# A change to a kernel

A Trainium2 kernel in raw Bass. Each change is traced through the code before it is run; then its result is given, and at the end why.

## The inputs

The reference program's inputs, by name, type and shape:

~~~text
x: float32 [64, 32, 256]
ctx_1024: float32 [64, 257, 256]
mask_Bx1xSxS2_bf0: bool [64, 1, 32, 257]
L0_xattn_q_w: float32 [256, 256]
L0_xattn_q_b: float32 [256]
L0_xattn_k_w: float32 [256, 256]
L0_xattn_k_b: float32 [256]
L0_xattn_v_w: float32 [256, 256]
L0_xattn_v_b: float32 [256]
L0_xattn_o_w: float32 [256, 256]
L0_xattn_o_b: float32 [256]
L0_attn_Wq: float32 [256, 256]
L0_attn_bq: float32 [256]
L0_attn_Wk: float32 [256, 256]
L0_attn_bk: float32 [256]
L0_attn_Wv: float32 [256, 256]
L0_attn_bv: float32 [256]
L0_attn_Wo: float32 [256, 256]
L0_attn_bo: float32 [256]
L0_ffn_weight: float8_e4m3fn [256, 256]
L0_ffn_weight_scale: float32 []
L0_ffn_bias: float32 [256]
L1_xattn_w_q: float32 [256, 256]
L1_xattn_b_q: float32 [256]
L1_xattn_w_k: float32 [256, 256]
L1_xattn_b_k: float32 [256]
L1_xattn_w_v: float32 [256, 256]
L1_xattn_b_v: float32 [256]
L1_xattn_w_o: float32 [256, 256]
L1_xattn_b_o: float32 [256]
L1_attn_gate_w1: float32 [256, 64]
L1_attn_gate_b1: float32 [64]
L1_attn_gate_w2: float32 [64, 32]
L1_attn_gate_b2: float32 [32]
L1_attn_U_w: float32 [256, 32]
L1_attn_V_w: float32 [256, 32]
L1_attn_conv_w: float32 [256, 3]
L1_attn_out_w: float32 [32, 256]
L1_attn_out_b: float32 [256]
L1_ffn_router_w: float32 [256, 8]
L1_ffn_router_b: float32 [8]
L1_ffn_sw1: float32 [256, 512]
L1_ffn_sb1: float32 [512]
L1_ffn_sw2: float32 [512, 256]
L1_ffn_sb2: float32 [256]
L1_ffn_rw1: float32 [8, 256, 512]
L1_ffn_rb1: float32 [8, 512]
L1_ffn_rw2: float32 [8, 512, 256]
L1_ffn_rb2: float32 [8, 256]
~~~

## The kernel

This version passes the check below. Parts that the changes do not touch are left out, as marked.

~~~python
from contextlib import ExitStack
import numpy as np
import concourse.bass as bass
from concourse import mybir
F32 = mybir.dt.float32
F32R = mybir.dt.float32r
BF16 = mybir.dt.bfloat16
I32 = mybir.dt.int32
U8 = mybir.dt.uint8
FP8 = mybir.dt.float8e4
ALU = mybir.AluOpType
ACT = mybir.ActivationFunctionType
AX = mybir.AxisListType
B, S, D = 64, 32, 256
SK = 257
SP = SK + SK % 2
P = 128
NT = B * S // P
BT = P // S
H, DH = 16, 16
G = H // BT
L = BT
LAST = 32 + 2 * G
KC = D // P
U = 4
R, GH = 32, 64
E, HID = 8, 512
HM = HID // P
TG = 4
TOP = 2
SLOTS = (TOP * B * S + E * (P - 1)) // P
SB = 4
EPS = 1e-5
MASKED = -1e30
CAUSAL = -1e9
def build(nc, a):
    with ExitStack() as ctx:
        def sb(name, shape, dt=F32):
            return ctx.enter_context(nc.sbuf_tensor(name, shape, dt))
        def sem(name):
            return ctx.enter_context(nc.semaphore(name))
        x1_weights = ctx.enter_context(ExitStack())
        def x1_sb(name, shape, dt=F32):
            return x1_weights.enter_context(nc.sbuf_tensor(name, shape, dt, side="right"))
        class Scratch(ExitStack):
            def __call__(self, name, shape, dt=F32):
                return self.enter_context(nc.sbuf_tensor(name, shape, dt))
        psum = ctx.enter_context(nc.psum_tensor("psum", [P, 8, 512], F32))
# ... lines 49 to 52 left out
        ident = sb("ident", [P, P])
# ... lines 54 to 70 left out
        def link(dve, ins, n=1):
            ins.then_inc(chain, 1)
            chained[0] += 1
            dve.wait_ge(chain, chained[0])
# ... lines 75 to 89 left out
        def dve_rstd(dve, n):
            dve.wait_ge(sqrt_ready, layers.index(n) + 1)
            r, s = ln_rstd[:, :], ln_tmp[:, 1, :]
            link(dve, nc.vector.reciprocal(r, ln_tmp[:, 0, :]))
            link(dve, nc.vector.scalar_tensor_tensor(out=s, in0=ln_mv[:, :, 1], scalar=eps[:, 0:1], in1=r,
                                                     op0=ALU.add, op1=ALU.mult))
            link(dve, nc.vector.tensor_tensor(s, s, r, ALU.mult))
            link(dve, nc.vector.tensor_scalar(s, s, -0.5, 1.5, ALU.mult, ALU.add))
            ins = nc.vector.tensor_tensor(r, r, s, ALU.mult)
            ins.then_inc(rstd_ready, 1)
            dve.wait_ge(rstd_ready, layers.index(n) + 1)
        def dve_normalise(t, out):
            return nc.vector.tensor_scalar(out, x[:, t, :], ln_mv[:, t, 0:1], ln_rstd[:, bass.ds(t, 1)],
                                           ALU.subtract, ALU.mult)
# ... lines 104 to 112 left out
        sm = {s: sem(f"small_{s}") for s in (
            "norm_ready", "xT_done", "xT_ready", "biased", "qk_done", "v_done", "v_ready", "rope_parts", "rope_ready", "qkT_done",
            "kbd_ready", "qT_ready", "scores_done", "max_ready", "shifted", "exp_ready", "sum_ready", "rinv_ready", "p_scaled",
            "pT_ready", "pv_done", "heads_ready", "oT_done", "oT_ready", "out_done", "x_biased", "x_updated", "stats_ready")}
# ... lines 117 to 126 left out
        def bank(u, k):
            return psum[:, 2 * u + k, :]
# ... lines 129 to 295 left out
                    nc.vector.tensor_tensor(qk, bank(u, 1), c.b_qk[:], ALU.add).then_inc(sm["biased"], 1)
# ... lines 297 to 308 left out
                    nc.vector.tensor_tensor(qk, cs3, sn3, ALU.add).then_inc(sm["rope_ready"], 1)
# ... lines 310 to 327 left out
                    nc.vector.tensor_reduce(top, sc, AX.X, ALU.max).then_inc(sm["max_ready"], 1)
# ... lines 329 to 380 left out
        ROUNDS = NT // U
# ... lines 382 to 503 left out
        J = BT * G
# ... lines 505 to 570 left out
        ORDER = [(0, "k0", 1, 0), (1, "k1", 1, 0), (2, "plT", 1, -1), (3, "v", 1, 0),
# ... lines 572 to 574 left out
        PIECES = len(ORDER)
        LEAD = 13
        HJ = J // 2
        STACK = 2 * 32 + HJ
        def kv_bank(n):
            return psum[:, n % 2, :]
        def place(kind, b=0):
            return next(n for n, (_, k, bb, _) in enumerate(ORDER) if (k, bb) == (kind, b))
        def kv_count(n, t):
            return PIECES // 2 * (t + 1) + n // 2 - (LEAD // 2 - n % 2)
        def kv_free(eng, n, t):
            eng.wait_ge(x1[f"kv{n % 2}_free"], kv_count(n, t))
        def kv_done(eng, n, t):
            eng.wait_ge(x1[f"kv{n % 2}_done"], kv_count(n, t))
        def kv_taken(eng, n, t):
            eng.wait_ge(x1[f"kv{n % 2}_free"], kv_count(n, t) + 1)
# ... lines 591 to 601 left out
        def parts(v, w):
            return ((v[0], w[0]), (v[0], w[1]), (v[1], w[0]))
# ... lines 604 to 737 left out
            def tile(t, par, before, own, after):
                there = {-1: before, 0: own, 1: after}
                for s in range(J):
                    if after:
                        if s in (3, 4):
                            context_high(act, t + 1, 1 - par, s - 3)
                        if s == 7:
                            mask(act, t + 1, 1 - par)
                        if s == 11:
                            hold(act, x1["qbd_ready"], 2 * (t + 1))
                            if not before:
                                act.wait_ge(x1["q_swapped"], NT // U)
                            queries_high(act, t + 1)
                    if own:
                        act.wait_ge(x1["max_ready"], J * t + s + 1)
                        nc.scalar.activation(x1_p[:, s, :], psum[:, 2 + s % 2, 0:SK], ACT.Exp, bias=x1_nmax[:, s:s + 1],
                                             accum_out=x1_sum[:, s:s + 1]).then_inc(x1["exp_ready"], 1)
                    for n, (at, _, _, whose) in enumerate(ORDER):
                        if at == s and there[whose]:
                            take(n, t)
# ... lines 758 to 805 left out
            def tile(t, par, before, own, after):
                there = {-1: before, 0: own, 1: after}
                for s in range(J):
                    if own:
                        dve.wait_ge(x1["scores_done"], J * t + s + 1)
                        nc.vector.tensor_reduce(x1_nmax[:, s:s + 1], psum[:, 2 + s % 2, 0:SK], AX.X, ALU.max,
                                                negate=True).then_inc(x1["max_ready"], 1)
                    if before if s < 2 else own:
                        dve.wait_ge(x1["pT_done"], J * t + s - 1)
                        if s >= 4 or before:
                            dve.wait_ge(x1["pv_done"], J * t + s - 3)
                        nc.vector.tensor_copy(x1_pT[:, s % 2, :, :].rearrange("p c n -> p (c n)"),
                                              psum[:, 4 + s % 2, 0:D]).then_inc(x1["pT_ready"], 1)
                    for n, (at, _, _, whose) in enumerate(ORDER):
                        if at == s - 1 and there[whose]:
                            take(n, t)
                    if s == 0 and own:
                        take(place("vl"), t - 1)
                    if s == 3 and before:
                        dve.wait_ge(x1["exp_ready"], J * t)
                        inverse(1, 2 * t - 1)
                    if s == 4 and before:
                        heads(1, 2 * t - 1)
                    if s == 11 and own:
                        dve.wait_ge(x1["exp_ready"], J * t + HJ)
                        inverse(0, 2 * t)
                    if s == 12 and own:
                        heads(0, 2 * t)
                    if s == 15 and before:
                        n = place("out")
                        hold(dve, x1[f"kv{n % 2}_free"], kv_count(n, t) + 1)
                        nc.vector.bn_stats(bn_out[:, bass.ds(t - 1, 1), :].rearrange("p o c -> p (o c)"),
                                           x[:, bass.ds(t - 1, 1), :].rearrange("p o c -> p (o c)")).then_inc(x1["stats_ready"], 1)
# ... lines 839 to 874 left out
            def tile(t, par, before, own, after):
                if after:
                    if before:
                        pool.wait_ge(x1["scores_done"], J * t)
                    x1_context(pool, t + 1, 1 - par)
                if own:
                    if before:
                        pool.wait_ge(x1["last_done"], 2 * t)
                    kv_taken(pool, place("vl"), t - 1)
                    shape = [STACK, 2, G, 64]
                    for h in range(2):
                        ins = nc.gpsimd.tensor_tensor(
                            x1_vlbd[:, h].rearrange("p (b g) d -> p b g d", b=2),
                            x1_vls[:, h * D:(h + 1) * D].rearrange("p (g d) -> p g d", g=G).unsqueeze(1).broadcast_to(shape),
                            row_pick[:].rearrange("p (b g) -> p b g", b=2).unsqueeze(3).broadcast_to(shape), ALU.mult)
                    ins.then_inc(x1["vlbd_ready"], 1)
                if after:
                    queries(t + 1)
                    for h in range(2):
                        pool.wait_ge(x1["scores_done"], J * t + HJ * (h + 1))
                        spread(t + 1, h)
# ... lines 896 to 908 left out
        def turned(u):
            return psum[:, 5 + 2 * (u // 2), (u % 2) * D:(u % 2 + 1) * D]
# ... lines 911 to 948 left out
            def turn(i):
                for u in range(U):
                    pe.wait_ge(mx["norm_ready"], U * i + u + 1)
                    for k in range(KC):
                        mm = nc.tensor.transpose(turned(u)[:, k * P:(k + 1) * P], sm_xn[:, u, k * P:(k + 1) * P], ident[:])
                    mm.then_inc(mx["xT_done"], 1)
# ... lines 955 to 1002 left out
        me_rb = sb("me_rb", [P, E])
        me_before = sb("me_before", [P, E, E])
        me = {s: sem(f"moe1_{s}") for s in (
            "weights_loaded", "experts_loaded", "lT_done", "lT_ready", "logits_done", "logits_read", "exp_ready", "sel_ready", "counted",
            "slots_ready", "expert_ready", "rows_written", "stored", "mixed")}
        used = {"norm_ready": "norm_ready", "xT_done": "qT_done", "xT_ready": "qT_ready", "up_done": "exponent_ready", "h_ready": "magic_ready", "down_done": "out_done", "acc_ready": "x_updated", "x_biased": "x_biased", "s_biased": "scaled", "s_h_ready": "q_ready", "s_up_done": "amax_ready", "hT_done": "added", "hT_ready": "stats_ready"}
        me.update({s: f8[was] for s, was in used.items()})
        later = {"sT_done": "xT_done", "sT_ready": "xT_ready", "y_done": "out_done", "y_ready": "x_updated"}
        me.update({s: mx[was] for s, was in later.items()})
        def ready(eng, name, n):
            eng.wait_ge(me[name], (NT if name in used or name in later else 0) + n)
        row_loaded = [sem(f"moe1_row_loaded{u}") for u in range(SB)]
        y_stored = [sem(f"moe1_y_stored{u}") for u in range(SB)]
        y_gathered = [sem(f"moe1_y_gathered{gr}") for gr in range(NT // TG)]
        me_rows = nc.dram_tensor("moe1_rows", (SLOTS * P, D), F32).ap()
        me_outs = nc.dram_tensor("moe1_outs", (SLOTS * P, D), F32).ap()
        NG = NT // TG
        PAIRS = U // 2
        def turned_tokens(i, v):
            return psum[:, PAIRS * (i % 2) + v, :]
        def logits():
            return psum[:, 7, 0:NT * E].rearrange("p (t e) -> p t e", t=NT)
        def counts(k):
            return psum[:, 6, k * NT * E:(k + 1) * NT * E]
        def moe_prep_vector(dve):
            dve.wait_ge(me["weights_loaded"], 16 * 11)
            dve_rstd(dve, "moe1")
            for t in range(NT):
                dve_normalise(t, me_xn[:, t, :]).then_inc(me["norm_ready"], 1)
        def moe_prep_tensor(pe):
            pe.wait_ge(me["weights_loaded"], 16 * 11)
            def turn(i):
                for v in range(PAIRS):
                    for n in range(2):
                        t = U * i + 2 * v + n
                        ready(pe, "norm_ready", t + 1)
                        for k in range(KC):
                            mm = nc.tensor.transpose(turned_tokens(i, v)[:, (n * KC + k) * P:(n * KC + k + 1) * P],
                                                     me_xn[:, t, k * P:(k + 1) * P], ident[:])
                    mm.then_inc(me["xT_done"], 1)
            turn(0)
            for i in range(NG):
                if i + 1 < NG:
                    turn(i + 1)
                ready(pe, "xT_ready", PAIRS * (i + 1))
                if i >= 2:
                    pe.wait_ge(me["lT_ready"], i - 1)
                for k in range(KC):
                    mm = nc.tensor.matmul(psum[0:E, 4 + i % 2, :], me_rw[:, k, :], me_xT[:, k, i * U * P:(i + 1) * U * P],
                                          start=(k == 0), stop=(k == KC - 1))
                mm.then_inc(me["lT_done"], 1)
            pe.wait_ge(me["lT_ready"], NG)
            for t in range(NT):
                mm = nc.tensor.transpose(psum[:, 7, t * E:(t + 1) * E], me_lT[:, t * P:(t + 1) * P], ident[0:E, 0:E])
            mm.then_inc(me["logits_done"], 1)
        def moe_prep_scalar(act):
            act_sqrt(act, "moe1")
            def turn(i):
                for v in range(PAIRS):
                    n = PAIRS * i + v
                    ready(act, "xT_done", n + 1)
                    nc.scalar.activation(me_xT[:, :, n * 2 * P:(n + 1) * 2 * P].rearrange("p k (u s) -> p k u s", u=2),
                                         turned_tokens(i, v).rearrange("p (u k s) -> p k u s", u=2, k=KC),
                                         ACT.Copy).then_inc(me["xT_ready"], 1)
            turn(0)
            for i in range(NG):
                if i + 1 < NG:
                    turn(i + 1)
                act.wait_ge(me["lT_done"], i + 1)
                nc.scalar.activation(me_lT[:, i * U * P:(i + 1) * U * P], psum[0:E, 4 + i % 2, :], ACT.Copy).then_inc(me["lT_ready"], 1)
            act.wait_ge(me["logits_read"], 1)
            nc.scalar.activation(me_pr[:], me_pr[:], ACT.Exp).then_inc(me["exp_ready"], 1)
        def moe_gates(dve):
            wide = [P, NT, E]
            dve.wait_ge(me["logits_done"], 1)
            link(dve, nc.vector.tensor_tensor(me_pr[:], logits(), me_rb[:].unsqueeze(1).broadcast_to(wide), ALU.add))
            link(dve, nc.vector.tensor_reduce(me_st[:], me_pr[:], AX.X, ALU.max))
            nc.vector.tensor_tensor(me_pr[:], me_pr[:], me_st[:].unsqueeze(2).broadcast_to(wide), ALU.subtract).then_inc(me["logits_read"], 1)
            dve.wait_ge(me["exp_ready"], 1)
            link(dve, nc.vector.tensor_reduce(me_st[:], me_pr[:], AX.X, ALU.add))
            link(dve, nc.vector.reciprocal(me_st[:], me_st[:]))
            link(dve, nc.vector.tensor_tensor(me_pr[:], me_pr[:], me_st[:].unsqueeze(2).broadcast_to(wide), ALU.mult))
            full = [P, NT, E, E]
            mine, other = me_pr[:].unsqueeze(3).broadcast_to(full), me_pr[:].unsqueeze(2).broadcast_to(full)
            link(dve, nc.vector.tensor_tensor(me_cmp, other, mine, ALU.is_equal))
            link(dve, nc.vector.tensor_tensor(me_cmp, me_cmp, me_before[:].unsqueeze(1).broadcast_to(full), ALU.mult))
            link(dve, nc.vector.tensor_tensor(me_cmp2, other, mine, ALU.is_gt))
            link(dve, nc.vector.tensor_tensor(me_cmp, me_cmp, me_cmp2, ALU.add))
            link(dve, nc.vector.tensor_reduce(me_rank[:], me_cmp, AX.X, ALU.add))
            nc.vector.tensor_scalar(me_sel[:].rearrange("p e t -> p t e"), me_rank[:], 2.0, None, ALU.is_lt).then_inc(me["sel_ready"], 1)
            for c in range(TOP):
                link(dve, nc.vector.tensor_scalar(me_pick[:, c], me_rank[:], float(c), None, ALU.is_equal))
        def moe_slots(dve):
            dve.wait_ge(me["counted"], 1)
            wide = [P, E, NT]
            before, count = (counts(k).rearrange("p (e t) -> p e t", e=E) for k in range(2))
            link(dve, nc.vector.tensor_tensor_scan(me_run[:].rearrange("p e t -> p (e t)"), me_keep[:], counts(1), 0.0, ALU.mult, ALU.add))
            link(dve, nc.vector.tensor_scalar(me_whole[:], me_run[:, :, NT - 1], float(P - 1), None, ALU.add))
            link(dve, nc.vector.tensor_scalar(me_whole[:], me_whole[:], B * S * TOP - P, None, ALU.bitwise_and))
            link(dve, nc.vector.tensor_copy(me_size[:], me_whole[:]))
            link(dve, nc.vector.tensor_tensor_scan(me_end[:], me_one[:], me_size[:], 0.0, ALU.mult, ALU.add))
            link(dve, nc.vector.tensor_tensor(me_size[:], me_end[:], me_size[:], ALU.subtract))
            link(dve, nc.vector.tensor_tensor(me_run[:], me_run[:], me_size[:].unsqueeze(2).broadcast_to(wide), ALU.add))
            link(dve, nc.vector.tensor_tensor(me_run[:], me_run[:], count, ALU.subtract))
            link(dve, nc.vector.tensor_tensor(me_run[:], me_run[:], before, ALU.add))
            both = [P, TOP, NT, E]
            link(dve, nc.vector.tensor_tensor(me_prod[:], me_pick[:],
                                              me_run[:].rearrange("p e t -> p t e").unsqueeze(1).broadcast_to(both), ALU.mult))
            link(dve, nc.vector.tensor_reduce(me_slot_f[:], me_prod[:], AX.X, ALU.add))
            nc.vector.tensor_copy(me_slot[:], me_slot_f[:]).then_inc(me["slots_ready"], 1)
            tiles = [1, SLOTS, E]
            link(dve, nc.vector.tensor_tensor(me_past[:], me_end[0:1].unsqueeze(1).broadcast_to(tiles),
                                              me_first[0:1].unsqueeze(2).broadcast_to(tiles), ALU.is_le))
            link(dve, nc.vector.tensor_reduce(me_owner_f[:], me_past[:], AX.X, ALU.add))
            nc.vector.tensor_scalar(me_owner[:], me_owner_f[:], float(E - 1), None, ALU.min).then_inc(me["expert_ready"], 1)
            link(dve, nc.vector.tensor_tensor(me_prod[:], me_pick[:], me_pr[:].unsqueeze(1).broadcast_to(both), ALU.mult))
            link(dve, nc.vector.tensor_reduce(me_gate[:], me_prod[:], AX.X, ALU.add))
        def shared_psum(gr, tau):
            return psum[:, 4 + tau // 2, (tau % 2) * D:(tau % 2) * D + D]
        def shared_tensor(pe, groups):
            def up(gr):
                for m in range(HM):
                    if gr > 0:
                        ready(pe, "h_ready", HM * (gr - 1) + m + 1)
                    for k in range(KC):
                        mm = nc.tensor.matmul(psum[:, m, :], me_ws[:, 0, k * HID + m * P:k * HID + (m + 1) * P],
                                              me_xT[:, k, gr * TG * P:(gr + 1) * TG * P], start=(k == 0), stop=(k == KC - 1))
                    mm.then_inc(me["up_done"], 1)
            def down(gr):
                if gr > 0:
                    ready(pe, "acc_ready", TG * gr)
                for m in range(HM):
                    ready(pe, "h_ready", HM * gr + m + 1)
                    for tau in range(TG):
                        mm = nc.tensor.matmul(shared_psum(gr, tau), me_h[:, gr % 2, m, tau * P:(tau + 1) * P],
                                              me_ws[:, 1, m * D:(m + 1) * D], start=(m == 0 and tau % 2 == 0),
                                              stop=(m == HM - 1), skip_group_check=True)
                mm.then_inc(me["down_done"], 1)
            if groups[0] > 0:
                ready(pe, "s_biased", SLOTS)
                ready(pe, "y_ready", SLOTS)
            up(groups[0])
            up(groups[1])
            for gr in groups:
                if gr == 0:
                    count_tokens(pe)
                down(gr)
                if gr + 2 in groups:
                    up(gr + 2)
        def count_tokens(pe):
            pe.wait_ge(me["sel_ready"], 1)
            for k in range(2):
                mm = nc.tensor.matmul(psum[:, 6, k * NT * E:(k + 1) * NT * E], me_count[:, k, :],
                                      me_sel[:].rearrange("p e t -> p (e t)"), start=(k == 0), stop=(k == 1), skip_group_check=True)
            mm.then_inc(me["counted"], 1)
        def shared_scalar(act, groups):
            for gr in groups:
                for m in range(HM):
                    if gr > 1:
                        ready(act, "down_done", gr - 1)
                    ready(act, "up_done", HM * gr + m + 1)
                    nc.scalar.activation(me_h[:, gr % 2, m, :], psum[:, m, :], ACT.Gelu, bias=me_b1[:, m:m + 1]).then_inc(me["h_ready"], 1)
        def shared_vector(dve, groups):
            for gr in groups:
                ready(dve, "down_done", gr + 1)
                ready(dve, "x_biased", TG * (gr + 1))
                for tau in range(TG):
                    t = TG * gr + tau
                    nc.vector.tensor_tensor(x[:, t, :], shared_psum(gr, tau), x[:, t, :], ALU.add).then_inc(me["acc_ready"], 1)
        def expert_of(eng, i):
            return eng.value_load(me_owner[0:1, i:i + 1], min_val=0, max_val=E - 1)
        def slot_tensor(pe):
            pe.wait_ge(me["expert_ready"], 1)
            pe.wait_ge(me["experts_loaded"], 16 * (E + 2))
            ready(pe, "h_ready", HM * NG // 2)
            ready(pe, "acc_ready", NT // 2)
            def turn(i):
                pe.wait_ge(row_loaded[i % SB], 16 * (i // SB + 1))
                if i >= 2:
                    ready(pe, "sT_ready", i - 1)
                for k in range(KC):
                    mm = nc.tensor.transpose(psum[:, 4 + i % 2, k * P:(k + 1) * P], me_row[:, i % SB, k * P:(k + 1) * P], ident[:])
                mm.then_inc(me["sT_done"], 1)
            turn(0)
            e = expert_of(pe, 0)
# ... lines 1188 to 1215 left out
        def slot_scalar(act):
            def turn(i):
                ready(act, "sT_done", i + 1)
                if i >= 2:
                    ready(act, "s_up_done", i - 1)
                nc.scalar.activation(me_sT[:, i % 2].rearrange("p k s -> p (k s)"), psum[:, 4 + i % 2, 0:D], ACT.Copy).then_inc(me["sT_ready"], 1)
            turn(0)
            for i in range(SLOTS):
                if i + 1 < SLOTS:
                    turn(i + 1)
                ready(act, "s_biased", i + 1)
                if i >= 2:
                    ready(act, "hT_done", i - 1)
                nc.scalar.activation(me_sh[:, i % 2, :], me_sb[:, i % 2, :], ACT.Gelu).then_inc(me["s_h_ready"], 1)
        def slot_vector(dve):
            dve.wait_ge(me["expert_ready"], 1)
            dve.wait_ge(me["experts_loaded"], 16 * (E + 2))
            e = expert_of(dve, 0)
            for i in range(SLOTS + 1):
                if i < SLOTS:
                    ready(dve, "s_up_done", i + 1)
                    if i >= 2:
                        ready(dve, "s_h_ready", i - 1)
                    b = me_eb1[:, bass.ds(e, 1), :].rearrange("p e c -> p (e c)")
                    nc.vector.tensor_tensor(me_sb[:, i % 2, :], psum[:, i % 2, :], b, ALU.add).then_inc(me["s_biased"], 1)
                if i > 0:
                    ready(dve, "y_done", i)
                    if i > SB:
                        dve.wait_ge(y_stored[(i - 1) % SB], 16 * ((i - 1) // SB))
                    b = me_eb2[:, bass.ds(own, 1), :].rearrange("p e c -> p (e c)")
                    nc.vector.tensor_tensor(me_y[:, (i - 1) % SB, :], psum[:, 6 + (i - 1) % 2, 0:D], b, ALU.add).then_inc(me["y_ready"], 1)
                own = e
                if i + 1 < SLOTS:
                    e = expert_of(dve, i + 1)
                if i < SLOTS:
                    ready(dve, "hT_done", i + 1)
                    if i >= 2:
                        ready(dve, "y_done", i - 1)
                    nc.vector.tensor_copy(me_hT[:, i % 2].rearrange("p m s -> p (m s)"), psum[:, 2 + i % 2, :]).then_inc(me["hT_ready"], 1)
        def mix_experts(dve, tokens):
            for t in tokens:
                dve.wait_ge(y_gathered[t // TG], 16 * TOP * TG)
                ready(dve, "acc_ready", t + 1)
                link(dve, nc.vector.scalar_tensor_tensor(out=x[:, t, :], in0=me_got[:, 0, t, :], scalar=me_gate[:, 0, t:t + 1], in1=x[:, t, :],
                                               op0=ALU.mult, op1=ALU.add))
                nc.vector.scalar_tensor_tensor(out=x[:, t, :], in0=me_got[:, 1, t, :], scalar=me_gate[:, 1, t:t + 1], in1=x[:, t, :],
                                               op0=ALU.mult, op1=ALU.add).then_inc(me["mixed"], 1)
        def moe_pool(pool):
            pool.wait_ge(me["weights_loaded"], 16 * 11)
            for t in range(NT):
                ready(pool, "norm_ready", t + 1)
                nc.gpsimd.tensor_tensor(x[:, t, :], x[:, t, :], me_b2[:], ALU.add).then_inc(me["x_biased"], 1)
            pool.wait_ge(me["slots_ready"], 1)
            for t in range(NT):
                for c in range(TOP):
                    nc.gpsimd.indirect_dma_start(me_rows, bass.IndirectOffsetOnAxis(me_slot[:, c, t:t + 1], 0), me_xn[:, t, :],
                                                 None).then_inc(me["rows_written"], 16)
            for u in range(SB):
                pool.wait_ge(y_stored[u], 16 * len(range(u, SLOTS, SB)))
            for t in range(NT):
                for c in range(TOP):
                    nc.gpsimd.indirect_dma_start(me_got[:, c, t, :], None, me_outs,
                                                 bass.IndirectOffsetOnAxis(me_slot[:, c, t:t + 1], 0)).then_inc(y_gathered[t // TG], 16)
        def moe_sync(sp):
            sp.wait_ge(mx["norm_ready"], 1)
            sp.wait_ge(mx["xT_done"], 1)
            sp.wait_ge(mx["xT_ready"], 1)
            sp.wait_ge(mx["x_biased"], 1)
            for dst, src in ((me_keep, "keep"), (me_one, "one"), (me_first, "first"), (me_count, "count")):
                sp.dma_start(dst[:], a[f"moe1_{src}"]).then_inc(me["weights_loaded"], 16)
            for e in range(E):
                sp.dma_start(me_w[:, e], a["moe1_w"][e]).then_inc(me["experts_loaded"], 16)
            for dst, src in ((me_eb1, "eb1"), (me_eb2, "eb2")):
                sp.dma_start(dst[:], a[f"moe1_{src}"]).then_inc(me["experts_loaded"], 16)
            sp.wait_ge(me["rows_written"], 16 * TOP * NT)
            def load(i):
                if i >= SB:
                    ready(sp, "sT_done", i - SB + 1)
                sp.dma_start(me_row[:, i % SB, :], me_rows[i * P:(i + 1) * P, :]).then_inc(row_loaded[i % SB], 16)
            for i in range(SB):
                load(i)
            for i in range(SLOTS):
                if i + SB < SLOTS:
                    load(i + SB)
                ready(sp, "y_ready", i + 1)
                sp.dma_start(me_outs[i * P:(i + 1) * P, :], me_y[:, i % SB, :]).then_inc(y_stored[i % SB], 16)
            for gr in range(NG):
                sp.wait_ge(me["mixed"], TG * (gr + 1))
                sp.dma_start(out_tiles[:, TG * gr:TG * (gr + 1), :], x[:, TG * gr:TG * (gr + 1), :]).then_inc(me["stored"], 16)
            sp.wait_ge(me["stored"], 16 * NG)
        with Scratch() as scratch:
            for c in smalls:
# ... lines 1308 to 1373 left out
        with Scratch() as scratch:
# ... lines 1375 to 1392 left out
            me_size = scratch("me_size", [P, E])
            me_end = scratch("me_end", [P, E])
            me_slot_f = scratch("me_slot_f", [P, TOP, NT])
            me_slot = scratch("me_slot", [P, TOP, NT], mybir.dt.uint32)
            me_gate = scratch("me_gate", [P, TOP, NT])
            me_past = scratch("me_past", [1, SLOTS, E])
            me_owner_f = scratch("me_owner_f", [1, SLOTS])
            me_owner = scratch("me_owner", [1, SLOTS], I32)
            me_row = scratch("me_row", [P, SB, D])
            me_sT = scratch("me_sT", [P, 2, KC, P])
            me_sb = scratch("me_sb", [P, 2, HID])
            me_sh = scratch("me_sh", [P, 2, HID])
            me_hT = scratch("me_hT", [P, 2, HM, P])
            me_y = scratch("me_y", [P, SB, D])
            me_lT = me_h[0:E, 0].rearrange("e m s -> e (m s)")
            me_cmp, me_cmp2 = (v[:].rearrange("p a (t e f) -> p (a t) e f", e=E, f=E) for v in (me_sb, me_sh))
        with Scratch() as scratch:
# ... lines 1410 to 1413 left out
        def _(sp):
# ... lines 1415 to 1433 left out
            for dst, src in ((x1_wq, "wq"), (x1_wk, "wk"), (x1_wv, "wv"), (x1_wo, "wo"), (x1_bq, "bq"), (x1_bk, "bk"),
                             (x1_bv, "bv"), (x1_bo, "bo")):
                sp.dma_start(dst[:], a[f"xattn1_{src}"]).then_inc(x1["weights_loaded"], 16)
            for dst, src in ((mx_w[:], "w"), (mx_b1[:], "b1"), (mx_w2[:], "w2"), (mx_b2[on_u, :], "b2"), (mx_conv[:], "conv"),
                             (mx_wo[on_u, :], "wo"), (mx_bo[:], "bo"), (mx_keep[on_v, :], "keep")):
                sp.dma_start(dst, a[f"mix1_{src}"]).then_inc(mx["weights_loaded"], 16)
            for dst, src in ((me_ws, "ws"), (me_b1, "b1"), (me_b2, "b2"), (me_rw, "rw"), (me_rb, "rb"), (me_before, "before")):
                sp.dma_start(dst[:], a[f"moe1_{src}"]).then_inc(me["weights_loaded"], 16)
            sp.dma_start(me_rows.rearrange("(p n) (k c) -> p (n k) c", p=P, c=P),
                         ident[:].unsqueeze(1).broadcast_to([P, SLOTS * KC, P])).then_inc(me["weights_loaded"], 16)
            sp.dma_start(x1_ctx[:], a["ctx"][0]).then_inc(x1["ctx_loaded"], 16)
            sp.dma_start(x1_mask8[:], a["mask"][0]).then_inc(x1["mask_loaded"], 16)
            with sp.Fori(1, NT) as t:
# ... lines 1447 to 1468 left out
        def _(act):
# ... lines 1470 to 1475 left out
            mix_scalar(act)
            moe_prep_scalar(act)
            nc.scalar.preload_act_table(ACT.Gelu)
            shared_scalar(act, range(NG // 2))
            slot_scalar(act)
            shared_scalar(act, range(NG // 2, NG))
        @block.vector
        def _(dve):
# ... lines 1484 to 1504 left out
            moe_prep_vector(dve)
            moe_gates(dve)
            moe_slots(dve)
            shared_vector(dve, range(NG // 2))
            slot_vector(dve)
            mix_experts(dve, range(0, NT // 2))
            for gr in range(NG // 2, NG):
# ... lines 1512 to 1514 left out
        def _(pool):
            pool.sem_inc(x1["mask_ready"], 1)
            nc.gpsimd.memset(sm_vbd[:], 0.0).then_inc(sm_zeroed, 1)
            pool.wait_ge(consts_loaded, 16 * 8)
            nc.gpsimd.tensor_copy(ident_b[:], ident[:]).then_inc(consts_cast, 1)
# ... lines 1520 to 1530 left out
def layout(inputs):
    f = {k: np.asarray(v) for k, v in inputs.items()}
    out = {}
    rows = lambda w: np.ascontiguousarray(w.reshape(KC, P, -1).transpose(1, 0, 2))
    wide = lambda v: np.ascontiguousarray(np.broadcast_to(v.reshape(1, -1), (P, v.size)))
# ... lines 1536 to 1589 left out
    out["moe1_keep"] = wide(np.tile((np.arange(NT) != 0).astype(np.float32), E))
    out["moe1_one"] = np.ones((P, E), np.float32)
    out["moe1_first"] = wide(P * np.arange(SLOTS, dtype=np.float32))
    out["moe1_count"] = np.stack([np.triu(np.ones((P, P), np.float32), 1), np.ones((P, P), np.float32)], axis=1)
    p = np.arange(P)
    out["ident"] = np.eye(P, dtype=np.float32)
    out["eps"] = np.full((P, 1), EPS, np.float32)
# ... lines 1597 to 1605 left out
    for row in range(3):
# ... lines 1607 to 1611 left out
def kernel(**inputs):
# ... lines 1613 to 1617 left out
    for name, v in arrays.items():
        args[name] = nc.dram_tensor(f"in_{name}", v.shape, mybir.dt.from_np(v.dtype), kind="ExternalInput").ap()
    args["out"] = nc.dram_tensor("out_x", (B * S, D), F32, kind="ExternalOutput").ap()
# ... lines 1621 to 1624 left out
~~~

## The check

Each version is built for the chip and then run in the instruction-level simulator with its race detector on. The run must end, and the outputs must be finite and agree with the reference within bounds. A version can fail by a data race, a semaphore race, a deadlock, NaN or inf, wrong values, a read of memory that it has not written, or a refusal by the build. The simulator fills memory that was never written with NaN and refuses most reads of bytes that still belong to an earlier tile.

## Change 1, to the kernel above

~~~diff
--- before.py
+++ after.py
@@ -1003,19 +1003,20 @@
         me_rb = sb("me_rb", [P, E])
         me_before = sb("me_before", [P, E, E])
         me = {s: sem(f"moe1_{s}") for s in (
-            "weights_loaded", "experts_loaded", "lT_done", "lT_ready", "logits_done", "logits_read", "exp_ready", "sel_ready", "counted",
-            "slots_ready", "expert_ready", "rows_written", "stored", "mixed")}
+            "weights_loaded", "experts_loaded", "lT_done", "lT_ready", "logits_read", "exp_ready", "slots_ready", "rows_written", "stored", "mixed")}
         used = {"norm_ready": "norm_ready", "xT_done": "qT_done", "xT_ready": "qT_ready", "up_done": "exponent_ready", "h_ready": "magic_ready", "down_done": "out_done", "acc_ready": "x_updated", "x_biased": "x_biased", "s_biased": "scaled", "s_h_ready": "q_ready", "s_up_done": "amax_ready", "hT_done": "added", "hT_ready": "stats_ready"}
         me.update({s: f8[was] for s, was in used.items()})
         later = {"sT_done": "xT_done", "sT_ready": "xT_ready", "y_done": "out_done", "y_ready": "x_updated"}
         me.update({s: mx[was] for s, was in later.items()})
+        early = {"low_ready": "xT_done", "high_ready": "xT_ready", "here_ready": "biased", "place_ready": "qk_done", "listed": "v_done", "list_ready": "v_ready", "counted": "rope_ready", "sel_ready": "max_ready", "expert_ready": "exp_ready", "logits_done": "scores_done"}
+        me.update({s: sm[was] for s, was in early.items()})
         def ready(eng, name, n):
-            eng.wait_ge(me[name], (NT if name in used or name in later else 0) + n)
+            eng.wait_ge(me[name], (NT if name in used or name in later else 2 * NT if name in early else 0) + n)
         row_loaded = [sem(f"moe1_row_loaded{u}") for u in range(SB)]
         y_stored = [sem(f"moe1_y_stored{u}") for u in range(SB)]
-        y_gathered = [sem(f"moe1_y_gathered{gr}") for gr in range(NT // TG)]
-        me_rows = nc.dram_tensor("moe1_rows", (SLOTS * P, D), F32).ap()
-        me_outs = nc.dram_tensor("moe1_outs", (SLOTS * P, D), F32).ap()
+        y_loaded = [sem(f"moe1_y_loaded{gr}") for gr in range(NT // TG)]
+        me_rows = nc.dram_tensor("moe1_rows", (NT * P, D), F32).ap()
+        me_outs = nc.dram_tensor("moe1_outs", ((TOP * NT + SLOTS) * P, D), F32).ap()
         NG = NT // TG
         PAIRS = U // 2
         def turned_tokens(i, v):
@@ -1025,12 +1026,12 @@
         def counts(k):
             return psum[:, 6, k * NT * E:(k + 1) * NT * E]
         def moe_prep_vector(dve):
-            dve.wait_ge(me["weights_loaded"], 16 * 11)
+            dve.wait_ge(me["weights_loaded"], 16 * 14)
             dve_rstd(dve, "moe1")
             for t in range(NT):
                 dve_normalise(t, me_xn[:, t, :]).then_inc(me["norm_ready"], 1)
         def moe_prep_tensor(pe):
-            pe.wait_ge(me["weights_loaded"], 16 * 11)
+            pe.wait_ge(me["weights_loaded"], 16 * 14)
             def turn(i):
                 for v in range(PAIRS):
                     for n in range(2):
@@ -1074,7 +1075,7 @@
             nc.scalar.activation(me_pr[:], me_pr[:], ACT.Exp).then_inc(me["exp_ready"], 1)
         def moe_gates(dve):
             wide = [P, NT, E]
-            dve.wait_ge(me["logits_done"], 1)
+            ready(dve, "logits_done", 1)
             link(dve, nc.vector.tensor_tensor(me_pr[:], logits(), me_rb[:].unsqueeze(1).broadcast_to(wide), ALU.add))
             link(dve, nc.vector.tensor_reduce(me_st[:], me_pr[:], AX.X, ALU.max))
             nc.vector.tensor_tensor(me_pr[:], me_pr[:], me_st[:].unsqueeze(2).broadcast_to(wide), ALU.subtract).then_inc(me["logits_read"], 1)
@@ -1093,7 +1094,7 @@
             for c in range(TOP):
                 link(dve, nc.vector.tensor_scalar(me_pick[:, c], me_rank[:], float(c), None, ALU.is_equal))
         def moe_slots(dve):
-            dve.wait_ge(me["counted"], 1)
+            ready(dve, "counted", 1)
             wide = [P, E, NT]
             before, count = (counts(k).rearrange("p (e t) -> p e t", e=E) for k in range(2))
             link(dve, nc.vector.tensor_tensor_scan(me_run[:].rearrange("p e t -> p (e t)"), me_keep[:], counts(1), 0.0, ALU.mult, ALU.add))
@@ -1109,7 +1110,19 @@
             link(dve, nc.vector.tensor_tensor(me_prod[:], me_pick[:],
                                               me_run[:].rearrange("p e t -> p t e").unsqueeze(1).broadcast_to(both), ALU.mult))
             link(dve, nc.vector.tensor_reduce(me_slot_f[:], me_prod[:], AX.X, ALU.add))
-            nc.vector.tensor_copy(me_slot[:], me_slot_f[:]).then_inc(me["slots_ready"], 1)
+            link(dve, nc.vector.tensor_copy(me_slot[:], me_slot_f[:].rearrange("p c t -> p (c t)")))
+            link(dve, nc.vector.tensor_scalar(me_part[:], me_slot[:], P - 1, None, ALU.bitwise_and))
+            nc.vector.tensor_copy(me_low[:], me_part[:]).then_inc(me["low_ready"], 1)
+            ready(dve, "low_ready", 1)
+            link(dve, nc.vector.tensor_tensor(me_high[:], me_slot_f[:].rearrange("p c t -> p (c t)"), me_low[:], ALU.subtract))
+            place = [P, TOP * NT, SLOTS]
+            nc.vector.tensor_tensor(me_at, me_high[:].unsqueeze(2).broadcast_to(place),
+                                    me_first[:].unsqueeze(1).broadcast_to(place), ALU.is_equal).then_inc(me["high_ready"], 1)
+            ready(dve, "high_ready", 1)
+            nc.vector.tensor_tensor(me_place[:, :, 1], me_at, me_tile[:].unsqueeze(2).broadcast_to(place),
+                                    ALU.mult).then_inc(me["place_ready"], 1)
+            for c in range(TOP):
+                tokens_here(c)
             tiles = [1, SLOTS, E]
             link(dve, nc.vector.tensor_tensor(me_past[:], me_end[0:1].unsqueeze(1).broadcast_to(tiles),
                                               me_first[0:1].unsqueeze(2).broadcast_to(tiles), ALU.is_le))
@@ -1117,6 +1130,21 @@
             nc.vector.tensor_scalar(me_owner[:], me_owner_f[:], float(E - 1), None, ALU.min).then_inc(me["expert_ready"], 1)
             link(dve, nc.vector.tensor_tensor(me_prod[:], me_pick[:], me_pr[:].unsqueeze(1).broadcast_to(both), ALU.mult))
             link(dve, nc.vector.tensor_reduce(me_gate[:], me_prod[:], AX.X, ALU.add))
+        def tokens_here(c):
+            here = [P, NT, P]
+            n = slice(c * NT, (c + 1) * NT)
+            nc.vector.tensor_tensor(me_here[:, n, :], me_low[:, n].unsqueeze(2).broadcast_to(here),
+                              me_lane[:].unsqueeze(1).broadcast_to(here), ALU.is_equal).then_inc(me["here_ready"], 1)
+        def moe_list(dve):
+            ready(dve, "listed", 1)
+            row, tile = (psum[:, 7, v * SLOTS:(v + 1) * SLOTS] for v in range(2))
+            link(dve, nc.vector.tensor_scalar(me_full[:], row, 0.0, None, ALU.is_gt))
+            link(dve, nc.vector.tensor_tensor(me_goal_f[:], me_full[:], me_spare[:], ALU.mult))
+            link(dve, nc.vector.tensor_tensor(me_goal_f[:], me_spare[:], me_goal_f[:], ALU.subtract))
+            link(dve, nc.vector.tensor_tensor(me_goal_f[:], me_goal_f[:], me_full[:], ALU.subtract))
+            link(dve, nc.vector.tensor_tensor(me_goal_f[:], me_goal_f[:], row, ALU.add))
+            link(dve, nc.vector.tensor_tensor(me_goal[:], me_goal_f[:], tile, ALU.add))
+            nc.vector.tensor_scalar(me_token[:], me_goal[:], B * S - 1, None, ALU.bitwise_and).then_inc(me["list_ready"], 1)
         def shared_psum(gr, tau):
             return psum[:, 4 + tau // 2, (tau % 2) * D:(tau % 2) * D + D]
         def shared_tensor(pe, groups):
@@ -1142,19 +1170,33 @@
                 ready(pe, "s_biased", SLOTS)
                 ready(pe, "y_ready", SLOTS)
             up(groups[0])
+            if groups[0] == 0:
+                count_tokens(pe)
             up(groups[1])
             for gr in groups:
-                if gr == 0:
-                    count_tokens(pe)
                 down(gr)
                 if gr + 2 in groups:
                     up(gr + 2)
+                elif gr == 0:
+                    list_tokens(pe)
         def count_tokens(pe):
-            pe.wait_ge(me["sel_ready"], 1)
+            ready(pe, "sel_ready", 1)
             for k in range(2):
                 mm = nc.tensor.matmul(psum[:, 6, k * NT * E:(k + 1) * NT * E], me_count[:, k, :],
                                       me_sel[:].rearrange("p e t -> p (e t)"), start=(k == 0), stop=(k == 1), skip_group_check=True)
             mm.then_inc(me["counted"], 1)
+        def list_tokens(pe):
+            ready(pe, "place_ready", 2)
+            for c in range(TOP):
+                ready(pe, "here_ready", c + 1)
+                for t in range(NT):
+                    n = c * NT + t
+                    mm = nc.tensor.matmul(psum[:, 7, 0:2 * SLOTS], me_here[:, n, :], me_place[:, n].rearrange("p v h -> p (v h)"),
+                                          start=(n == 0), stop=(n == TOP * NT - 1))
+            mm.then_inc(me["listed"], 1)
+        def tokens_place(act):
+            ready(act, "high_ready", 1)
+            nc.scalar.activation(me_place[:, :, 0], me_at, ACT.Copy, scale=me_row1[:, 0:1]).then_inc(me["place_ready"], 1)
         def shared_scalar(act, groups):
             for gr in groups:
                 for m in range(HM):
@@ -1172,7 +1214,7 @@
         def expert_of(eng, i):
             return eng.value_load(me_owner[0:1, i:i + 1], min_val=0, max_val=E - 1)
         def slot_tensor(pe):
-            pe.wait_ge(me["expert_ready"], 1)
+            ready(pe, "expert_ready", 1)
             pe.wait_ge(me["experts_loaded"], 16 * (E + 2))
             ready(pe, "h_ready", HM * NG // 2)
             ready(pe, "acc_ready", NT // 2)
@@ -1221,14 +1263,14 @@
                 nc.scalar.activation(me_sT[:, i % 2].rearrange("p k s -> p (k s)"), psum[:, 4 + i % 2, 0:D], ACT.Copy).then_inc(me["sT_ready"], 1)
             turn(0)
             for i in range(SLOTS):
-                if i + 1 < SLOTS:
-                    turn(i + 1)
                 ready(act, "s_biased", i + 1)
                 if i >= 2:
                     ready(act, "hT_done", i - 1)
                 nc.scalar.activation(me_sh[:, i % 2, :], me_sb[:, i % 2, :], ACT.Gelu).then_inc(me["s_h_ready"], 1)
+                if i + 1 < SLOTS:
+                    turn(i + 1)
         def slot_vector(dve):
-            dve.wait_ge(me["expert_ready"], 1)
+            ready(dve, "expert_ready", 1)
             dve.wait_ge(me["experts_loaded"], 16 * (E + 2))
             e = expert_of(dve, 0)
             for i in range(SLOTS + 1):
@@ -1254,51 +1296,55 @@
                     nc.vector.tensor_copy(me_hT[:, i % 2].rearrange("p m s -> p (m s)"), psum[:, 2 + i % 2, :]).then_inc(me["hT_ready"], 1)
         def mix_experts(dve, tokens):
             for t in tokens:
-                dve.wait_ge(y_gathered[t // TG], 16 * TOP * TG)
+                dve.wait_ge(y_loaded[t // TG], 16 * TOP)
                 ready(dve, "acc_ready", t + 1)
                 link(dve, nc.vector.scalar_tensor_tensor(out=x[:, t, :], in0=me_got[:, 0, t, :], scalar=me_gate[:, 0, t:t + 1], in1=x[:, t, :],
                                                op0=ALU.mult, op1=ALU.add))
                 nc.vector.scalar_tensor_tensor(out=x[:, t, :], in0=me_got[:, 1, t, :], scalar=me_gate[:, 1, t:t + 1], in1=x[:, t, :],
                                                op0=ALU.mult, op1=ALU.add).then_inc(me["mixed"], 1)
         def moe_pool(pool):
-            pool.wait_ge(me["weights_loaded"], 16 * 11)
+            pool.wait_ge(me["weights_loaded"], 16 * 14)
             for t in range(NT):
                 ready(pool, "norm_ready", t + 1)
                 nc.gpsimd.tensor_tensor(x[:, t, :], x[:, t, :], me_b2[:], ALU.add).then_inc(me["x_biased"], 1)
-            pool.wait_ge(me["slots_ready"], 1)
-            for t in range(NT):
-                for c in range(TOP):
-                    nc.gpsimd.indirect_dma_start(me_rows, bass.IndirectOffsetOnAxis(me_slot[:, c, t:t + 1], 0), me_xn[:, t, :],
-                                                 None).then_inc(me["rows_written"], 16)
-            for u in range(SB):
-                pool.wait_ge(y_stored[u], 16 * len(range(u, SLOTS, SB)))
-            for t in range(NT):
-                for c in range(TOP):
-                    nc.gpsimd.indirect_dma_start(me_got[:, c, t, :], None, me_outs,
-                                                 bass.IndirectOffsetOnAxis(me_slot[:, c, t:t + 1], 0)).then_inc(y_gathered[t // TG], 16)
+            ready(pool, "list_ready", 1)
+            pool.wait_ge(me["rows_written"], 16 * NG)
+            def gather(i):
+                if i >= SB:
+                    ready(pool, "sT_done", i - SB + 1)
+                nc.gpsimd.indirect_dma_start(me_row[:, i % SB, :], None, me_rows,
+                                             bass.IndirectOffsetOnAxis(me_token[:, i:i + 1], 0)).then_inc(row_loaded[i % SB], 16)
+            for i in range(SB):
+                gather(i)
+            for i in range(SLOTS):
+                if i + SB < SLOTS:
+                    gather(i + SB)
+                ready(pool, "y_ready", i + 1)
+                nc.gpsimd.indirect_dma_start(me_outs, bass.IndirectOffsetOnAxis(me_goal[:, i:i + 1], 0), me_y[:, i % SB, :],
+                                             None).then_inc(y_stored[i % SB], 16)
         def moe_sync(sp):
             sp.wait_ge(mx["norm_ready"], 1)
             sp.wait_ge(mx["xT_done"], 1)
             sp.wait_ge(mx["xT_ready"], 1)
             sp.wait_ge(mx["x_biased"], 1)
-            for dst, src in ((me_keep, "keep"), (me_one, "one"), (me_first, "first"), (me_count, "count")):
+            for dst, src in ((me_keep, "keep"), (me_one, "one"), (me_first, "first"), (me_count, "count"), (me_lane, "lane"),
+                             (me_tile, "tile"), (me_spare, "spare"), (me_row1, "row1")):
                 sp.dma_start(dst[:], a[f"moe1_{src}"]).then_inc(me["weights_loaded"], 16)
             for e in range(E):
                 sp.dma_start(me_w[:, e], a["moe1_w"][e]).then_inc(me["experts_loaded"], 16)
             for dst, src in ((me_eb1, "eb1"), (me_eb2, "eb2")):
                 sp.dma_start(dst[:], a[f"moe1_{src}"]).then_inc(me["experts_loaded"], 16)
-            sp.wait_ge(me["rows_written"], 16 * TOP * NT)
-            def load(i):
-                if i >= SB:
-                    ready(sp, "sT_done", i - SB + 1)
-                sp.dma_start(me_row[:, i % SB, :], me_rows[i * P:(i + 1) * P, :]).then_inc(row_loaded[i % SB], 16)
-            for i in range(SB):
-                load(i)
-            for i in range(SLOTS):
-                if i + SB < SLOTS:
-                    load(i + SB)
-                ready(sp, "y_ready", i + 1)
-                sp.dma_start(me_outs[i * P:(i + 1) * P, :], me_y[:, i % SB, :]).then_inc(y_stored[i % SB], 16)
+            rows = me_rows.rearrange("(t p) c -> p t c", p=P)
+            for gr in range(NG):
+                ready(sp, "norm_ready", TG * (gr + 1))
+                sp.dma_start(rows[:, TG * gr:TG * (gr + 1), :], me_xn[:, TG * gr:TG * (gr + 1), :]).then_inc(me["rows_written"], 16)
+            for u in range(SB):
+                sp.wait_ge(y_stored[u], 16 * len(range(u, SLOTS, SB)))
+            outs = me_outs[0:TOP * NT * P, :].rearrange("(n p) c -> p n c", p=P)
+            for gr in range(NG):
+                for c in range(TOP):
+                    n = c * NT + TG * gr
+                    sp.dma_start(me_got[:, c, TG * gr:TG * (gr + 1), :], outs[:, n:n + TG, :]).then_inc(y_loaded[gr], 16)
             for gr in range(NG):
                 sp.wait_ge(me["mixed"], TG * (gr + 1))
                 sp.dma_start(out_tiles[:, TG * gr:TG * (gr + 1), :], x[:, TG * gr:TG * (gr + 1), :]).then_inc(me["stored"], 16)
@@ -1393,17 +1439,33 @@
             me_size = scratch("me_size", [P, E])
             me_end = scratch("me_end", [P, E])
             me_slot_f = scratch("me_slot_f", [P, TOP, NT])
-            me_slot = scratch("me_slot", [P, TOP, NT], mybir.dt.uint32)
+            me_slot = scratch("me_slot", [P, TOP * NT], I32)
+            me_part = scratch("me_part", [P, TOP * NT], I32)
+            me_low = scratch("me_low", [P, TOP * NT])
+            me_high = scratch("me_high", [P, TOP * NT])
+            me_lane = scratch("me_lane", [P, P])
+            me_tile = scratch("me_tile", [P, TOP * NT])
+            me_spare = scratch("me_spare", [P, SLOTS])
+            me_row1 = scratch("me_row1", [P, 1])
+            me_full = scratch("me_full", [P, SLOTS])
+            me_goal_f = scratch("me_goal_f", [P, SLOTS])
+            me_goal = scratch("me_goal", [P, SLOTS], mybir.dt.uint32)
+            me_token = scratch("me_token", [P, SLOTS], mybir.dt.uint32)
             me_gate = scratch("me_gate", [P, TOP, NT])
             me_past = scratch("me_past", [1, SLOTS, E])
             me_owner_f = scratch("me_owner_f", [1, SLOTS])
             me_owner = scratch("me_owner", [1, SLOTS], I32)
-            me_row = scratch("me_row", [P, SB, D])
-            me_sT = scratch("me_sT", [P, 2, KC, P])
+            me_in = scratch("me_in", [P, SB * D + 2 * KC * P])
+            me_row = me_in[:, 0:SB * D].rearrange("p (u c) -> p u c", u=SB)
+            me_sT = me_in[:, SB * D:].rearrange("p (i k s) -> p i k s", i=2, k=KC)
+            me_place = me_in[:].bitcast(BF16)[:, 0:TOP * NT * 2 * SLOTS].rearrange("p (n v h) -> p n v h", v=2, h=SLOTS)
             me_sb = scratch("me_sb", [P, 2, HID])
             me_sh = scratch("me_sh", [P, 2, HID])
-            me_hT = scratch("me_hT", [P, 2, HM, P])
-            me_y = scratch("me_y", [P, SB, D])
+            me_at = me_sh[:].rearrange("p i c -> p (i c)").bitcast(BF16)[:, 0:TOP * NT * SLOTS].rearrange("p (n h) -> p n h", h=SLOTS)
+            me_out = scratch("me_out", [P, 2 * HM * P + SB * D])
+            me_hT = me_out[:, 0:2 * HM * P].rearrange("p (i m s) -> p i m s", i=2, m=HM)
+            me_y = me_out[:, 2 * HM * P:].rearrange("p (u c) -> p u c", u=SB)
+            me_here = me_out[:].bitcast(BF16).rearrange("p (n q) -> p n q", q=P)
             me_lT = me_h[0:E, 0].rearrange("e m s -> e (m s)")
             me_cmp, me_cmp2 = (v[:].rearrange("p a (t e f) -> p (a t) e f", e=E, f=E) for v in (me_sb, me_sh))
         with Scratch() as scratch:
@@ -1439,8 +1501,6 @@
                 sp.dma_start(dst, a[f"mix1_{src}"]).then_inc(mx["weights_loaded"], 16)
             for dst, src in ((me_ws, "ws"), (me_b1, "b1"), (me_b2, "b2"), (me_rw, "rw"), (me_rb, "rb"), (me_before, "before")):
                 sp.dma_start(dst[:], a[f"moe1_{src}"]).then_inc(me["weights_loaded"], 16)
-            sp.dma_start(me_rows.rearrange("(p n) (k c) -> p (n k) c", p=P, c=P),
-                         ident[:].unsqueeze(1).broadcast_to([P, SLOTS * KC, P])).then_inc(me["weights_loaded"], 16)
             sp.dma_start(x1_ctx[:], a["ctx"][0]).then_inc(x1["ctx_loaded"], 16)
             sp.dma_start(x1_mask8[:], a["mask"][0]).then_inc(x1["mask_loaded"], 16)
             with sp.Fori(1, NT) as t:
@@ -1476,7 +1536,9 @@
             mix_scalar(act)
             moe_prep_scalar(act)
             nc.scalar.preload_act_table(ACT.Gelu)
-            shared_scalar(act, range(NG // 2))
+            shared_scalar(act, [0])
+            tokens_place(act)
+            shared_scalar(act, [1])
             slot_scalar(act)
             shared_scalar(act, range(NG // 2, NG))
         @block.vector
@@ -1505,6 +1567,7 @@
             moe_prep_vector(dve)
             moe_gates(dve)
             moe_slots(dve)
+            moe_list(dve)
             shared_vector(dve, range(NG // 2))
             slot_vector(dve)
             mix_experts(dve, range(0, NT // 2))
@@ -1590,6 +1653,10 @@
     out["moe1_keep"] = wide(np.tile((np.arange(NT) != 0).astype(np.float32), E))
     out["moe1_one"] = np.ones((P, E), np.float32)
     out["moe1_first"] = wide(P * np.arange(SLOTS, dtype=np.float32))
+    out["moe1_lane"] = wide(np.arange(P, dtype=np.float32))
+    out["moe1_tile"] = wide(P * np.arange(TOP * NT, dtype=np.float32))
+    out["moe1_spare"] = (P * (TOP * NT + np.arange(SLOTS))[None] + np.arange(P)[:, None]).astype(np.float32)
+    out["moe1_row1"] = (1 + np.arange(P, dtype=np.float32)).reshape(P, 1)
     out["moe1_count"] = np.stack([np.triu(np.ones((P, P), np.float32), 1), np.ones((P, P), np.float32)], axis=1)
     p = np.arange(P)
     out["ident"] = np.eye(P, dtype=np.float32)
~~~

### Trace

1. Hunks in order.
- `me`: eleven names now map to `sm[...]` with offset `2 * NT` = 32. `y_gathered` becomes `y_loaded`. `me_rows` is 2048 rows; `me_outs` is (32+39)*128 rows.
- Prep waits: 16*11 becomes 16*14.
- `moe_slots`, `tokens_here`, `moe_list`: DVE splits the slot into low and high, builds `me_at`, `me_place`, `me_here`, and reads bank 7.
- `shared_tensor`: `count_tokens` moves between the two `up` calls; `list_tokens` follows `down(0)`. ACT gains `tokens_place`.
- `slot_scalar`: `turn(i + 1)` moves after Gelu.
- `moe_pool`, `moe_sync`: Pool gathers rows and scatters outputs; SP stores `me_xn` and loads `me_got`.
- Scratch: small tensors; `me_in`, `me_out` and `me_sh` are shared by views.
- The `ident` fill of `me_rows` goes; `layout` gains four inputs.

2. Semaphore counts. Six loads precede in the block (`me_ws` to `me_before`), the fill is gone, and SP adds eight: 14, matching `16 * 14`. Can a reused `sm` semaphore hold anything but 32? Printed increments such as `biased`, `rope_ready` and `max_ready` are one per tile body, which fits two uses over 16 tiles. The number of uses and the other bodies are left out. `me["exp_ready"]` keeps its own semaphore, while `expert_ready` takes `sm["exp_ready"]`, so there is no name collision. `place_ready` has two incrementers, DVE and ACT, and its only wait is for 32+2, which needs both. `here_ready` reaches 33 and 34 from DVE alone.

3. View sizes. SLOTS = (4096+1016)//128 = 39. `me_in` holds 1024+512 = 1536 words, 3072 bf16; `me_place` needs 32*2*39 = 2496. `me_sh` gives 2048 bf16 for `me_at`'s 1248. `me_out` holds 2048 words = 4096 bf16 = 32*128, exactly `me_here`. All fit. The small additions total about 1.8 KB; the rest of the total is left out.

4. Arithmetic. A slot s splits into `me_low` = s & 127 and `me_high` = s - low, compared with `me_first` = 128*h. Are the bf16 operands exact? Row 1+p is at most 128. Tile 128*n is at most 128*31, a five-bit number times 128. Both are exact. The matmul sums over token partition p: out[q, v*39+h]. Each (q,h) receives at most one token, so `row` is p+1 and `tile` is 128n, or both are 0.
- Full: spare - spare - 1 + p + 1 + 128n = 128n+p, with n = c*16+t. `& 2047` leaves 128t+p, the token row.
- Empty: goal is 128*(32+h)+q, at most 128*70+127 = 9087, inside 71*128 = 9088 rows; its token is masked into 0..2047.

Thus every gather is within bounds and finite without the removed fill. Rows 0..4095 of `me_outs` are each written once, and those alone are reloaded.

5. DVE chain. `me_slot` and `me_part` are linked. `me_low` increments `low_ready` and DVE waits 33 before using it. `me_high` is linked. `me_at` increments `high_ready`, then DVE waits. `me_goal_f` is updated in place, each step linked; `me_goal` is linked before `me_token`'s increment of `list_ready`, so Pool sees both. Each new instruction with PSUM has one PSUM tensor input. The skill page says raw-bit mode passes integers unconverted; the masks act on I32 and uint32 tensors, as `me_whole`'s mask does with an integer immediate.

6. Aliases. Does `me_at` overwrite a live `me_cmp2`? The last use in `moe_gates` is linked on DVE. ACT reads `me_at`, then increments `place_ready`; PE waits for it, then `listed`, then DVE's later `s_biased`, before ACT writes `me_sh`. ACT writes `me_place[:, :, 0]` and DVE `[:, :, 1]`: separate 39-element runs. Pool fills `me_row` only after `list_ready`, which follows `listed`, attached to the last matmul reading `me_place` and `me_here`. ACT writes `me_sT` after `sT_done`, later still. DVE writes `me_hT` and `me_y` after `moe_list`. All ordered.

7. PSUM. Counts stay in bank 6, now between `up(0)` and `up(1)`, which use banks 0 to 3. Bank 7 held logits; `list_tokens` waits `place_ready`, which DVE reaches after reading the logits. Its 32 matmuls have one `start` at n=0 and 78 columns, so one group. `down` uses banks 4 and 5. Slot outputs reach bank 7 only after `ready(pe, "acc_ready", NT // 2)`, and DVE queues `shared_vector` after the linked reads of `moe_list`. No two engines meet there.

8. Deadlock in the shared part. PE: up(0), counts (waits `sel_ready`), up(1) (waits h_ready 1..4). ACT: group 0's Gelu, then `high_ready`, which DVE gives after `counted`; then group 1's Gelu. PE: down(0), `list_tokens`; group 2 is not in range(0,2), so the `elif` runs. DVE leaves `moe_list` on `listed`, adds group 0 and releases down(1), which waits `acc_ready` 4. The cycle that would arise with `list_tokens` after down(1) is absent. In the second call groups are 2 and 3, so neither new call fires.

9. Slot loop. ACT i=0: sT 0 exists, it waits `s_biased` 1, Gelu 0, then turn(1). At i=1 turn(2) waits `s_up_done` 1, already implied. At i=38 no turn follows. `up(i)` needs sT i+1, made at the end of iteration i-1, whose needs are slot i-1's bias and `hT_done` i-2. PE turn(i+1) waits `sT_ready` i, earlier still. PE's main loop is left out, but nothing printed closes a cycle.

10. DMA. SP stores four groups of `me_xn` after `norm_ready` 4, 8, 12, 16; Pool waits 64 for all four, so intermediate counts cannot mislead. Gather 4 waits `sT_done` 1 before reusing buffer 0; gather 38 waits 35. Scatter i waits `y_ready` i+1; DVE's reuse wait at i=5 is `y_stored[0]` 16. The skill's DMA page warns that indices must be unique within one scatter: within a column, full rows are distinct tokens and empty ones are distinct spares, above 4095. SP then waits 16 times 10, 10, 10, 9 for buffers 0 to 3 before reading `me_outs`. Each `y_loaded` gets two DMAs, and DVE waits 32.

11. ACT operand: `ACT.Copy` with `scale=me_row1[:, 0:1]`. The skill's ScalarE page allows a [128,1] pointer scale, and names copy among the functions in every set, so the Gelu table suffices. `me_row1` is loaded under `weights_loaded`, which DVE waited for before `high_ready`.

12. Do early loads of `me_lane`, `me_tile`, `me_spare`, `me_row1` touch memory still used by the mix layer? SP waits one increment each of the `mx` norm, transposes and bias, the same gate as `me_count` and `me_w`. These four sit further along in the scratch; addresses of the mix buffers are left out. This remains open, without a printed overlap.

13. Weighing. No printed line yields a fault. The riskiest access is the gather into `me_row` over `me_place`, closed by `ready(pool, "list_ready", 1)` behind `listed`. The unseen `sm` counts and the scratch placement of the four early loads hold the remaining doubt. The forecast is a pass.

Verdict before the run: it passes the check (chance of passing: 75 in 100).

### Result

The version passed the check. It also gave the right result on a Trainium2 chip.

## Why change 1 passed

A near version deadlocked:

~~~text
DeadlockException: Deadlock detected!
simulate(): machine quiescent with 16 timeline(s) still parked — deadlock:
  core 0 I-11176: parked on SemWait { wait: SyncWait { sync_type: semaphore, id: 117, ant_name: Some("small_v_ready"), wait_mode: sem_ge_imm, wait_value: Some(33), wait_reg: None }, receive_overhead_ns: 8 }
  core 0 I-213: parked on SemWait { wait: SyncWait { sync_type: semaphore, id: 238, ant_name: Some("moe1_y_stored0"), wait_mode: sem_ge_imm, wait_value: Some(160), wait_reg: None }, receive_overhead_ns: 0 }
[cut]
~~~

From that version to this one:

~~~diff
--- before.py
+++ after.py
@@ -1537,5 +1537,7 @@
             moe_prep_scalar(act)
             nc.scalar.preload_act_table(ACT.Gelu)
-            shared_scalar(act, range(NG // 2))
+            shared_scalar(act, [0])
+            tokens_place(act)
+            shared_scalar(act, [1])
             slot_scalar(act)
             shared_scalar(act, range(NG // 2, NG))
~~~

The easiest place to break is the count on `place_ready`. `list_tokens` starts with `ready(pe, "place_ready", 2)`, a wait for 32 + 2 = 34. The DVE raises it once, on `me_place[:, :, 1]`; the other increment comes only from the ACT instruction in `tokens_place`, which also writes `me_place[:, :, 0]`. The call `tokens_place(act)` between `shared_scalar(act, [0])` and `shared_scalar(act, [1])` keeps this right.

The near version calls `shared_scalar(act, range(NG // 2))` and never `tokens_place`, so by the code `place_ready` stops at 33. PE then never does `listed`, the DVE stays in `moe_list`, and `list_ready`, which is `sm["v_ready"]`, never reaches 33. The message shows a timeline parked on `small_v_ready` at 33: Pool's `ready(pool, "list_ready", 1)`. With no scatter issued, `moe1_y_stored0` never reaches 160, SP's wait for 16 * 10. The PE wait itself is not among the uncut lines, so that link is read from the code; the repair, whose only new work is the `tokens_place(act)` call, bears it out.

The call's position is also safe: ACT waits `high_ready`, which needs only `counted`, and `count_tokens` precedes `up(1)`. `list_tokens` comes before `down(1)`, whose `acc_ready` wait needs the DVE past `moe_list`. The deciding rule, that a wait needs every counted increment issued, comes from the code.

The trace in hindsight. The forecast was right. Step 2 decided it: "`place_ready` has two incrementers, DVE and ACT, and its only wait is for 32+2, which needs both"; step 8 then closed the order of `tokens_place` and `list_tokens`. One false count: step 1 says "eleven names now map to `sm[...]`", but `early` has ten entries. The other numbers recount. Step 2's `sm` totals and step 12's scratch placement rested on left-out lines; the passing run with its race detector settles both for the simulator, and the chip gave the right result. Step 9 left PE's main slot loop unseen; the run ended, so it does not block.

To carry over. When one buffer's halves are written by two engines that raise one shared semaphore, check that each producer function is actually called on its engine, and before any work there that depends on the consumer.
